# A change to a kernel

A Trainium2 kernel in raw Bass. Each change is traced through the code before it is run; then its result is given, and at the end why.

## The inputs

The reference program's inputs, by name, type and shape:

~~~text
x: float32 [2500, 512]
src: int32 [40000]
dst: int32 [40000]
edge_type_10: int32 [40000]
edge_weight: float32 [40000]
L0_gnn_Wq: float32 [2, 512, 512]
L0_gnn_bq: float32 [2, 512]
L0_gnn_Wk: float32 [2, 512, 512]
L0_gnn_bk: float32 [2, 512]
L0_gnn_Wv: float32 [2, 512, 512]
L0_gnn_bv: float32 [2, 512]
L0_gnn_Ws: float32 [2, 512, 512]
L0_gnn_bs: float32 [2, 512]
L0_gnn_W1: float32 [512, 1024]
L0_gnn_b1: float32 [1024]
L0_gnn_W2: float32 [1024, 512]
L0_gnn_b2: float32 [512]
L0_gnn_ln_g: float32 [512]
L0_gnn_ln_b: float32 [512]
~~~

## The kernel

This version passes the check below. Parts that the changes do not touch are left out, as marked.

~~~python
import concourse.bass as bass
from concourse import mybir
from contextlib import ExitStack
F32 = mybir.dt.float32
F32R = mybir.dt.float32r
U8 = mybir.dt.uint8
BF16 = mybir.dt.bfloat16
I32 = mybir.dt.int32
ALU = mybir.AluOpType
ACT = mybir.ActivationFunctionType
AX = mybir.AxisListType
P = 128
NODES, EDGES, C, HEADS, LAYERS = 2500, 40000, 512, 8, 2
HID = 2 * C
D = C // HEADS
# ... lines 16 to 18 left out
ROWS = BLOCKS * P
TPS = 2
# ... lines 21 to 23 left out
FINE = FINE_ROWS + BLOCKS - 1
FINE_GROUPS = -(-FINE // P)
FINE_TABLE = FINE_GROUPS * P
SCORE_STEPS = -(-FINE // TPS)
STEPS = SCORE_STEPS
TILES = STEPS * TPS
# ... lines 30 to 33 left out
HALF = 8
TAIL = SCORE_STEPS % HALF
BODY = 2 * HALF
USES = BODY + 1
HALVES = -(-STEPS // HALF)
LISTED = HALVES * HALF
MIXED = -(-STEPS // BODY)
LONE = BLOCKS + BLOCKS % 2
RING, V_RING = HALF, BODY
# ... lines 43 to 46 left out
HOT_STEPS, HOTS = 2, 4
# ... lines 48 to 57 left out
BIG = 1e30
PAD_DST = 1 << 20
EPS = 1e-5
assert TILES == FINE and LISTED * TPS <= SCORED and LONE // TPS <= STEPS // BODY
assert SCORED <= FINE_TABLE and SCORED == -(-SCORE_STEPS // HALF) * HALF * TPS
# ... lines 63 to 66 left out
class Phase:
    def __init__(self, nc, stack, tag):
        self.nc, self.stack, self.tag, self.sems = nc, stack, tag, []
    def sb(self, name, shape, dt=F32):
        return self.stack.enter_context(self.nc.sbuf_tensor(f"{self.tag}_{name}", shape, dt))
    def ps(self, name, shape):
        return self.stack.enter_context(self.nc.psum_tensor(f"{self.tag}_{name}", shape, F32))
    def sem(self, name):
        self.sems.append(self.nc.alloc_semaphore(f"{self.tag}_{name}"))
        return self.sems[-1]
# ... lines 77 to 79 left out
def chain(eng, sem):
    count = [0]
    def link(ins):
        count[0] += 1
        ins.then_inc(sem, 1)
        eng.wait_ge(sem, count[0])
# ... lines 86 to 92 left out
        ph = Phase(nc, stack, "const")
# ... lines 94 to 118 left out
def first_keys(nc, k):
    with ExitStack() as stack:
        ph = Phase(nc, stack, "keys0")
# ... lines 122 to 131 left out
        split_at = (w_k, k.wq, k.w_v, k.w_skip)
        bias_rows = (k.bq, k.bv, k.bs)
        half = lambda i: slice(i * KC // 2, (i + 1) * KC // 2)
# ... lines 135 to 137 left out
        count, start = ph.sb("count", [P, BLOCKS + 1]), ph.sb("start", [P, BLOCKS + 1])
        start_i, stop = ph.sb("start_i", [P, BLOCKS + 1], I32), ph.sb("stop", [P, BLOCKS])
        rows_i = ph.sb("rows_i", [P, BLOCKS], I32)
        first, size, begins, ends_at = (ph.sb(n, [P, BLOCKS]) for n in ("first", "size", "begins", "ends_at"))
        share, share_first, share_begins, share_ends = (ph.sb(n, [P, 2, BLOCKS]) for n in
                                                        ("share", "share_first", "share_begins", "share_ends"))
        passed, rank, place, order = (ph.sb(n, [P, BLOCKS]) for n in ("passed", "rank", "place", "order"))
        pairs, pairs_i = ph.sb("pairs", [P, 1]), ph.sb("pairs_i", [P, 1], I32)
        before, sizes_before = ph.sb("before", [P, BLOCKS, BLOCKS]), ph.sb("sizes_before", [P, 2, BLOCKS, BLOCKS])
# ... lines 147 to 209 left out
        MIXED_GROUP = P // TPS // BODY
# ... lines 211 to 214 left out
        with nc.Block(no_gpsimd_drain=True) as block:
            @block.sync
            def _(sp):
# ... lines 218 to 225 left out
                for b in range(BLOCKS):
# ... lines 227 to 241 left out
                    sp.dma_start(k.k_d[b * P:(b + 1) * P, :], k_out[:, b % KS, :]).then_inc(k_stored[b % KS], 16)
# ... lines 243 to 261 left out
            def _(pool):
                pool.wait_ge(w_hi, 1)
                nc.gpsimd.tensor_tensor(k.wq[1][:], raw[:, 1], k.wq[0][:].bitcast(F32), ALU.subtract).then_inc(w_lo, 1)
                nc.gpsimd.memset(k.edge[:], 0.0).then_inc(edge_cleared, 1)
                pool.wait_ge(rows_known, 1)
                for g in range(FINE_GROUPS):
                    at = bass.IndirectOffsetOnAxis(ap=row_i[1][:, g:g + 1], axis=0)
                    nc.gpsimd.indirect_dma_start(fine_src_i[:, g, :], None,
                                                 k.src.rearrange("r (t e) -> (r t) e", e=P), at).then_inc(fine_in, 16)
                    nc.gpsimd.indirect_dma_start(fine_dst_i[:, g, :], None,
                                                 k.dst.rearrange("(r e) -> r e", e=P), at).then_inc(fine_in, 16)
                pool.wait_ge(rows_known, 2)
                for g in range(FINE_GROUPS):
                    at = bass.IndirectOffsetOnAxis(ap=row_i[0][:, g:g + 1], axis=0)
                    nc.gpsimd.indirect_dma_start(src_i[:, g, :], None,
                                                 k.src.rearrange("r (t e) -> (r t) e", e=P), at).then_inc(edges_in, 16)
                    nc.gpsimd.indirect_dma_start(sdst_i[:, g, :], None,
# ... lines 279 to 287 left out
            def _(pe):
                def turn(b):
# ... lines 290 to 296 left out
                def turn_tables():
# ... lines 298 to 301 left out
                    for which, table in enumerate((fine_src, key)):
                        for g in range(FINE_GROUPS):
                            last = nc.tensor.transpose(fine_pair(which, g), table[:, g, :], k.ident[:])
                    last.then_inc(tables_turned, 1)
                def turn_steps():
# ... lines 307 to 309 left out
                    for i in range(2):
                        for g in range(FINE_GROUPS):
# ... lines 312 to 314 left out
                            nc.tensor.matmul(mixed_ps[:, i, g * m:(g + 1) * m], of_entry[0][:, g, i:i + 1],
                                             k.ident[:, 1:P:TPS * BODY], start=True, stop=True)
                    for which, table in enumerate((src_f, local)):
                        for g in range(FINE_GROUPS):
                            last = nc.tensor.transpose(pair(which, g), table[:, g, :], k.ident[:])
# ... lines 320 to 339 left out
                turn(0)
                turn(1)
# ... lines 342 to 346 left out
                for b in range(1, BLOCKS):
                    if b + 1 < BLOCKS:
                        turn(b + 1)
# ... lines 350 to 353 left out
                    if b == 1:
                        pe.wait_ge(counted, 1)
                        nc.tensor.matmul(small[:, 0:BLOCKS + 1], k.ones[:], count[:], start=True, stop=True).then_inc(summed, 1)
# ... lines 357 to 365 left out
            def _(act):
# ... lines 367 to 381 left out
                def take_sources():
                    act.wait_ge(tables_turned, 1)
                    for g in range(FINE_GROUPS):
                        at = listed(g, SCORED)
                        last = nc.scalar.copy(k.src_t[:, at], fine_pair(0, g)[:, 0:at.stop - at.start])
# ... lines 387 to 390 left out
                def take_step_sources():
                    act.wait_ge(steps_turned, 1)
                    for g in range(FINE_GROUPS):
                        at = listed(g, SCORED)
                        nc.scalar.copy(k.step_src[:, at], pair(0, g)[:, 0:at.stop - at.start])
# ... lines 396 to 426 left out
            def _(dve):
# ... lines 428 to 447 left out
                def count_below(first, stop):
                    for b in range(first, stop):
                        last = v.tensor_scalar(below[:, b, :], dst_f[:], float(b * P), 0.0, ALU.is_lt, ALU.add,
                                               accum_out=count[:, b:b + 1])
                    return last
                SHIFT = P.bit_length() - 1
                def sizes():
# ... lines 455 to 460 left out
                    link(v.tensor_copy(first[:], rows_i[:]))
# ... lines 462 to 464 left out
                    link(v.tensor_tensor(size[:], stop[:], first[:], ALU.subtract))
# ... lines 466 to 494 left out
                def tiles_of_places():
# ... lines 496 to 498 left out
                    v.tensor_tensor(of_block[1][:, 1, :], first[:], begins[:], ALU.subtract)
# ... lines 500 to 502 left out
                def lone_tiles():
# ... lines 504 to 507 left out
                    v.tensor_copy(share_first[:, 1], first[:])
                    link(v.tensor_tensor(share[:, 0], size[:], share[:, 1], ALU.subtract))
                    v.tensor_tensor(share_first[:, 0], first[:], share[:, 1], ALU.add)
# ... lines 511 to 522 left out
                def entries_of_steps():
                    m = TPS * BODY
# ... lines 525 to 538 left out
                def rows_of_steps():
# ... lines 540 to 544 left out
                    link(v.tensor_tensor(sizes_before[:, 0, 0, :], begins[:], first[:], ALU.subtract))
# ... lines 546 to 679 left out
                    if 1 <= b < BLOCKS - 1:
                        low_part(b + 1)
                    take_keys(b)
                    between(b)
        ph.give_back()
def side_product(nc, out, xt, w, bias, ones, c, n):
    if c == KC:
        return nc.tensor.matmul(out, ones, bias, start=False, stop=True)
    a, b = ((0, 0), (0, 1), (1, 0))[n]
# ... lines 689 to 708 stand in the diff
        for turn in range(turns):
            gather_half(turns * it + turn, turn, it)
    for turn in range(halves % turns):
        gather_half(halves // turns * turns + turn, turn, halves // turns)
    if steps % HALF:
        gather_half(halves, halves % turns, halves // turns, steps % HALF)
def score(nc, k, layer):
    with ExitStack() as stack:
        ph = Phase(nc, stack, f"score{layer}")
# ... lines 718 to 721 left out
        rows = in_work(RING * TPS * C).rearrange("p (r t n) -> p r t n", t=TPS, n=C)
        prod = in_work(PRODS * TPS * C).rearrange("p (r t n) -> p r t n", t=TPS, n=C)
        index = in_work(2 * HALF * TPS).bitcast(I32).rearrange("p (q n) -> p q n", q=2)
# ... lines 725 to 739 left out
        gathered_before = [layer * -(-(SCORE_STEPS - r) // RING) for r in range(RING)]
        first_index, index_ready = ph.sem("first_index"), ph.sem("index_ready")
        asked = ph.sem("asked")
        local_in = [ph.sem(f"local_in{i}") for i in range(LOCALS)]
        squared, hot_ready, q_ready = ph.sem("squared"), ph.sem("hot_ready"), ph.sem("q_ready")
        multiplied, dve_summed = ph.sem("multiplied"), ph.sem("dve_summed")
# ... lines 746 to 748 left out
        v_product, v_done, v_stored = ph.sem("v_product"), ph.sem("v_done"), ph.sem("v_stored")
        skip_product, skip_done, skip_stored = ph.sem("skip_product"), ph.sem("skip_done"), ph.sem("skip_stored")
        if later:
            w_raw_in = [ph.sem("w_raw_in0"), ph.sem("w_raw_in1")]
            w_hi, w_lo = ph.sem("w_hi"), ph.sem("w_lo")
            matrices, split_at = (k.Wv, k.Ws), (k.w_v, k.w_skip)
        FULL = (BLOCKS - 1) // 2
        PAIRS = HALF // HOT_STEPS
        assert FULL * 2 + 1 == BLOCKS - 1 and SCORE_STEPS == BLOCKS * HALF + TAIL and TAIL % HOT_STEPS == 0 and 2 < TAIL < HALF
# ... lines 758 to 765 stand in the diff
                for s in range(EARLY):
                    for t in range(TPS):
                        at = bass.IndirectOffsetOnAxis(ap=k.step_src[:, s * TPS + t:s * TPS + t + 1], axis=0)
                        nc.gpsimd.indirect_dma_start(k.v_ring[:, s, t, :], None, k.v_d, at).then_inc(k.v_in[s], 16)
            @block.sync
            def _(sp):
                def load_local(pair, slot):
                    sp.dma_start(local[:, slot, :], k.local_d[bass.ds(sp.snap(pair * PAIR), PAIR)].partition_broadcast(P)
                                 ).then_inc(local_in[slot], 16)
# ... lines 775 to 789 left out
                def run_half(half, q, skip_before, place, next_place, now_base):
# ... lines 791 to 803 left out
                    if place is not None:
                        node = first_node(place)
                        sp.wait_ge(v_done, half + 2)
                        sp.dma_start(k.v_d[bass.ds(node, P), :], v_out[:]).then_inc(v_stored, 16)
# ... lines 808 to 827 left out
                sp.dma_start(k.v_d[bass.ds(node, P), :], v_out[:]).then_inc(v_stored, 16)
                run_half(1, 1, 1, 2, 3, True)
                with sp.Fori(1, FULL) as it:
# ... lines 831 to 843 left out
            def _(pe):
                pe.sem_inc(q_ready, RING)
                def product(item, u, half):
                    which, i = item // SIDE, item % SIDE
                    c, n = (KC, 0) if i == SIDE - 1 else (i // 3, i % 3)
                    out, w, done = ((new_q, k.wq, q_product), (new_v, k.w_v, v_product), (new_skip, k.w_skip, skip_product))[which]
# ... lines 850 to 862 left out
                def body(it, sides):
                    for h in range(len(sides)):
                        half = 2 * it + h
                        u = 1 - h
                        items = {"all": range(OUTS * SIDE), "rest": range(SIDE, OUTS * SIDE), None: ()}[sides[h]]
                        for s in range(HALF if len(sides) == 2 else TAIL):
                            n = BODY * it + HALF * h + s
                            if s * TPS % HALF == 0:
                                places = eight_values(nc, mybir.EngineType.PE, k.place_row, HALF * TPS * half + s * TPS, BLOCKS - 1)
                            if s % HOT_STEPS == 0:
                                pe.wait_ge(hot_ready, PAIRS * half + s // HOT_STEPS + 1)
                            if s == Q_BY and sides[h] == "all":
                                pe.wait_ge(q_split, half + 2)
                            pe.wait_ge(multiplied, n + RING - 1)
                            for t in range(TPS):
                                parts = q[:, bass.ds(places[s * TPS % HALF + t] * (2 * C), 2 * C)]
                                e = (s % HOT_STEPS * TPS + t) * P
                                for part in range(2):
                                    last = nc.tensor.matmul(q_ps[s % 2][:, t, :], hot[:, s // HOT_STEPS % 2, e:e + P],
                                                            parts[:, part * C:(part + 1) * C], start=part == 0, stop=part == 1)
                            last.then_inc(q_ready, 1)
                            for i in range(s * PER_STEP, (s + 1) * PER_STEP):
                                if i < len(items):
                                    if i == 0:
                                        pe.wait_ge(xt_in[u], 16 * (it + h + 1))
                                    product(items[i], u, half)
                pe.wait_ge(xt_in[0], 16)
                for i in range(SIDE):
                    c, n = (KC, 0) if i == SIDE - 1 else (i // 3, i % 3)
                    last = side_product(nc, new_q[:], xt[:, 0], k.wq, k.bias[0:2, :], k.ones[0:2, :].bitcast(F32R), c, n)
                last.then_inc(q_product, 1)
                pe.wait_ge(q_split, 1)
                with pe.Fori(0, FULL) as it:
                    body(it, ("all", "all"))
                body(FULL, ("all", "rest"))
                body(FULL + 1, (None,))
            @block.vector
            def _(dve):
                def multiply(step, s, times):
                    dve.wait_ge(k.k_in[s % RING], 16 * TPS * (gathered_before[s % RING] + times))
                    dve.wait_ge(q_ready, step)
                    dve.wait_ge(dve_summed, step)
                    nc.vector.tensor_tensor(prod[:, s % PRODS], q_ps[s % 2][:], rows[:, s % RING], ALU.mult
                                            ).then_inc(multiplied, 1)
                def add_up(n, step, s):
                    dve.wait_ge(multiplied, step)
                    nc.vector.tensor_reduce(
                        k.edge[:, bass.ds(n * TPS + 1, TPS), :],
                        prod[:, s % PRODS].rearrange("p t (h d) -> p t h d", d=D), AX.X, ALU.add
# ... lines 912 to 920 left out
                sources = k.src_t
                dve.sem_inc(index_ready, 1)
                dve.sem_inc(multiplied, RING)
                dve.sem_inc(dve_summed, PRODS + RING)
# ... lines 925 to 931 left out
                def body(it, sides, weights=False):
                    for h in range(len(sides)):
                        half = 2 * it + h
                        n = BODY * it + HALF * h
                        ends = len(sides) == 1
                        steps = TAIL if ends else HALF
                        step = None
                        for s in range(steps):
                            before, step = step, dve.snap(n + (s + RING + 1))
                            multiply(step, s, half + 1)
                            if s == 0 and not ends:
                                nc.vector.tensor_copy(index[:, 1 - h, :], sources[:, bass.ds((half + 1) * HALF * TPS, HALF * TPS)]
                                                      ).then_inc(index_ready, 1)
                            if weights and h == 0 and s in (0, 2):
                                weight_low(s // 2)
                            if s > 0:
                                add_up(n + s - 1, before, s - 1)
                            if s == 1 and sides[h][0]:
                                take_skip(half)
                            if s == 3 and sides[h][1]:
                                q_low(half + 1)
                        add_up(n + steps - 1, step, steps - 1)
                q_low(0)
                body(0, ((False, True), (True, True)), later)
                with dve.Fori(1, FULL) as it:
                    body(it, ((True, True), (True, True)))
                body(FULL, ((True, True), (True, False)))
                body(FULL + 1, ((True, False),))
            @block.scalar
            def _(act):
# ... lines 962 to 968 left out
                def one_hot(pair, part, slot, times):
                    act.wait_ge(local_in[part], 16 * times)
                    nc.scalar.activation(hot[:, slot, :], local[:, part, :], ACT.Square, bias=k.iota_col[:, 0:1], scale=-1.0
                                         ).then_inc(squared, 1)
                    act.wait_ge(squared, pair + 1)
                    nc.scalar.activation(hot[:, slot, :], hot[:, slot, :].bitcast(F32), ACT.Relu, bias=k.ones[:, 0:1], scale=-1.0
# ... lines 975 to 985 left out
                def body(it, sides, weights=False):
                    ends = len(sides) == 1
                    for s in range(TAIL if ends else BODY):
                        half = 2 * it + s // HALF
                        n = BODY * it + s
                        if s % HOT_STEPS == HOT_STEPS - 1 and not (ends and s >= TAIL - 2 * HOT_STEPS + 1):
                            ahead = s % HALF // HOT_STEPS + 2
                            act.wait_ge(multiplied, n + RING + 1)
                            one_hot(PAIRS * half + ahead, ahead % LOCALS, ahead % 2, half + ahead // LOCALS + 1)
                        if weights and s == 0:
                            weight_high(1)
                        if s % HALF == 2 and sides[s // HALF][0]:
                            q_hi(half + 1)
                        if s % HALF == (6 if sides[s // HALF][0] else 3) and sides[s // HALF][1]:
                            take_v(half)
                if later:
                    body(0, ((True, True), (True, True)), True)
                with act.Fori(1 if later else 0, FULL) as it:
                    body(it, ((True, True), (True, True)))
                body(FULL, ((True, True), (False, True)))
                body(FULL + 1, ((False, False),))
    return ph
def soften_collect(nc, k, layer, scored):
    more = layer + 1 < LAYERS
    with ExitStack() as stack:
        ph = Phase(nc, stack, f"coll{layer}")
        ph.sb("rows_room", [P, V_RING, TPS, C])
        rows = k.v_ring
# ... lines 1014 to 1017 left out
        TURNS = 2 * V_RING // HALF
        index = ph.sb("index", [P, TURNS, HALF * TPS], I32)
# ... lines 1020 to 1029 left out
        with ExitStack() as early:
            fwd, bwd = (early.enter_context(nc.sbuf_tensor(f"coll{layer}_{n}", [P, SLOTS], F32)) for n in ("fwd", "bwd"))
        if more:
# ... lines 1033 to 1042 left out
            matrices, split_at = (k.Wk, k.Wq), (w_k, k.wq)
# ... lines 1044 to 1047 left out
        n_sums = 2 if more else 3
        sums = [banks[:, 2 * i:2 * i + 2, 0:AGG // 2] for i in range(n_sums)]
        sum_slots = [u % n_sums for u in range(USES)]
        def uses_since(u):
            return next(d for d in range(1, USES + 1) if sum_slots[(u - d) % USES] == sum_slots[u])
        def uses_before(half):
            return USES * (half // 2) + half % 2 * (HALF + 1)
        out_ps, xt_ps = [banks[:, 4, :], banks[:, 5, :]], banks[:, 6, :]
        e_ps = banks[:, 7, 0:2 * HALF * TPS * HEADS].rearrange("p (u t h) -> p u t h", u=2, h=HEADS)
        iota_ps = banks[:, 7, 512 - P:512]
        sorted_out, turned, minus_known = ph.sem("sorted_out"), ph.sem("turned"), ph.sem("minus_known")
        PIECES = (range(0, 8), range(8, CT))
        ends_ready, ends_turned = ph.sem("ends_ready"), ph.sem("ends_turned")
        carry_ready, carry_turned = ph.sem("carry_ready"), ph.sem("carry_turned")
        first_met, max_known, others_in = ph.sem("first_met"), ph.sem("max_known"), ph.sem("others_in")
        less_max, raised, back, steps = ph.sem("less_max"), ph.sem("raised"), ph.sem("back"), ph.sem("steps")
# ... lines 1064 to 1069 stand in the diff
        hot_ready, ev_dve, ev_act = ph.sem("hot_ready"), ph.sem("ev_dve"), ph.sem("ev_act")
        squared = ph.sem("squared")
        summed, added = ph.sem("summed"), ph.sem("added")
        e_taken, e_placed = ph.sem("e_taken"), ph.sem("e_placed")
        if more:
            raw_in = [ph.sem("raw_in0"), ph.sem("raw_in1")]
            w_hi, w_lo = ph.sem("w_hi"), ph.sem("w_lo")
            rows_in, rows_high, rows_split, rows_put = (ph.sem(n) for n in ("rows_in", "rows_high", "rows_split", "rows_put"))
            skip_in, x_steps, x_ready, x_turned = (ph.sem(n) for n in ("skip_in", "x_steps", "x_ready", "x_turned"))
            hi_ready, lo_ready, product, k_taken = (ph.sem(n) for n in ("hi_ready", "lo_ready", "product", "k_taken"))
# ... lines 1080 to 1085 stand in the diff
            pure = (j + 1) * (TILES - lone) // (BLOCKS * TPS)
            return pure + next(n for n in range(lone // TPS + 1) if n == lone // TPS or BODY * n - n >= pure)
        assert all(steps_by(j, lone) <= HALF * (j + READY) for j in range(BLOCKS - 1) for lone in range(0, LONE + 1, TPS))
        assert all(BODY * (j // 2) < HALF * (j + READY) for j in range(BLOCKS))
        scores = k.edge[:, 1:SCORED + 1, :].rearrange("p (c g) h -> p g c h", g=CT)
        flat = lambda x: x[:].rearrange("p h c -> p (h c)")
        flip = lambda x: x[:, ::-1]
        QUART = 4
        QUARTS = -(-CT // QUART)
        back_bank = lambda n: big[:, n % 4 * 512:(n % 4 + 1) * 512]
        BY_ACT = QUARTS - 4
        def quarter(n):
            m = min(QUART, CT - n * QUART)
            return (scores[:, n * QUART:n * QUART + m],
                    back_bank(n)[:, 0:m * P].rearrange("p (g c h) -> p g c h", g=m, h=HEADS))
        def wait_from(eng, sem, count):
            if not isinstance(count, int) or count > 0:
                eng.wait_ge(sem, count)
        def node_block(eng, j):
            return eng.value_load(order_up[0:1, bass.ds(j, 1)], min_val=0, max_val=BLOCKS - 1)
# ... lines 1106 to 1114 stand in the diff
                for i in range(2):
                    sp.dma_start(others[i][:], k.others_d[i]).then_inc(others_in, 16)
                def load(half, turn):
                    sp.dma_start(index[:, turn, :], k.step_src[:, bass.ds(half * n, n)]).then_inc(index_in[turn], 16)
                def load_when_free(half, turn, times=None):
                    count = USES + uses_before(turn - (TURNS - 1))
                    sp.wait_ge(ev_dve, count if times is None else 2 * USES * times + count)
                    load(half, turn % TURNS)
                def load_raw(m, i):
# ... lines 1124 to 1136 left out
                def store_k(j, u):
                    node = first_node(j)
                    sp.wait_ge(k_taken, j + 1)
                    sp.dma_start(k.k_d[bass.ds(node, P), :], k_out[:, u, :]).then_inc(k_stored[u], 16)
                def blocks_in(half, turn, times=None):
                    if times is not None:
                        load_when_free(half + (TURNS - 1), turn + TURNS - 1, times)
                    elif half + TURNS - 1 < HALVES:
                        load_when_free(half + TURNS - 1, half + TURNS - 1)
                    store_xt(half - (READY + 1), (turn + READY + 1) % 2)
                    if times is not None or half >= READY + 2:
                        store_k(half - (READY + 2), (turn + READY) % 2)
                    load_skip(half - (READY - 1))
                for turn in range(TURNS - 1):
                    sp.sem_inc(index_in[turn], 16)
                sp.wait_ge(first_index, 1)
                load(TURNS - 1, TURNS - 1)
                if not more:
                    with sp.Fori(1, HALVES // TURNS) as it:
                        for turn in range(TURNS):
                            load_when_free(TURNS * it + turn, turn, it)
                    for half in range(HALVES // TURNS * TURNS, HALVES):
                        load_when_free(half, half)
                else:
# ... lines 1161 to 1179 left out
                    with sp.Fori(1, 4) as it:
                        for turn in range(4):
                            blocks_in(4 * it + turn, turn, it)
# ... lines 1183 to 1193 left out
            def _(pe):
# ... lines 1195 to 1222 left out
                def turn(j):
# ... lines 1224 to 1237 left out
                def body(it, turns, products, n_steps=BODY):
                    for s in range(n_steps):
                        h = s // HALF
                        if s % HOT_STEPS == 0:
                            pe.wait_ge(hot_ready, BODY // HOT_STEPS * it + s // HOT_STEPS + 1)
                        step = pe.snap(USES * it + (s + 2 + USES))
                        pe.wait_ge(ev_dve, step)
                        pe.wait_ge(ev_act, step)
                        for t in range(TPS):
                            u = t if s == 0 else s + 1
                            if s == 0 or t == 0:
                                if s > 0 and uses_since(u) == n_sums:
                                    pe.wait_ge(added, step)
                                else:
                                    pe.wait_ge(added, USES * it + (u + 1 + USES + n_sums - uses_since(u)))
                            m = hot[:, s // HOT_STEPS % HOTS, (s % HOT_STEPS) * TPS + t, :]
                            for part in range(2):
                                last = nc.tensor.matmul(sums[sum_slots[u]][:, part, :], m,
                                                        ev[:, s % EVS, t, part * AGG // 2:(part + 1) * AGG // 2],
                                                        start=s == 0 or t == 0, stop=s == 0 or t == TPS - 1)
                            if s == 0 or t == TPS - 1:
                                last.then_inc(summed, 1)
                        if products[h]:
                            each = 2 if n_steps == BODY else -(-SIDE // n_steps)
                            key_product(2 * it + h - (READY + 1), (h + READY + 1) % 2,
                                        range(each * (s % HALF), min(each * (s % HALF) + each, SIDE)))
                        if turns[h] and s % HALF == 5:
                            turn(2 * it + h - READY)
                if not more:
                    with pe.Fori(0, LOOPS) as it:
                        body(it, (False, False), (False, False))
                    body(LOOPS, (False,), (False,), LAST_STEPS)
                else:
                    body(0, (False, False), (False, False))
                    body(1, (True, True), (False, True))
                    body(2, (True, True), (True, True))
                    with pe.Fori(3, LOOPS) as it:
                        body(it, (True, True), (True, True))
                    body(LOOPS, (True,), (True,), LAST_STEPS)
                    key_product(BLOCKS - 2, 0, range(SIDE - KC))
                    turn(BLOCKS - 1)
# ... lines 1279 to 1281 left out
            def _(dve):
                dve.sem_inc(ev_dve, USES)
                link = chain(dve, steps)
                v = nc.vector
                scan = lambda out, flags, data, first: v.tensor_tensor_scan(out, flags, data, first, ALU.add, ALU.max)
# ... lines 1287 to 1292 left out
                first = -BIG
                for n, piece in enumerate(PIECES):
                    at = slice(piece[0] * P, (piece[-1] + 1) * P)
                    dve.wait_ge(turned, n + 1)
                    link(scan(fwd[:, at], before[:, at], big[:, at], first))
                    first = fwd[:, at.stop - 1:at.stop]
# ... lines 1299 to 1327 left out
                        v.scalar_tensor_tensor(bwd[:, at], others[1][:, at], carry_col[:, 1:2], bwd[:, at], ALU.add, ALU.max
                                               ).then_inc(max_known, 1)
                def one_hot(pair, slot):
                    n = HOT_STEPS * TPS
                    nc.vector.tensor_tensor(hot[:, slot], iota_ps.unsqueeze(1).to_broadcast([P, n, P]),
                                            local_now[:, bass.ds(pair * n, n)].unsqueeze(2).to_broadcast([P, n, P]),
                                            ALU.is_equal).then_inc(hot_ready, 1)
                def place_e(half, u):
                    dve.wait_ge(e_taken, half + 1)
                    nc.vector.tensor_copy(e_ps[:, u], e_now[:, u]).then_inc(e_placed, 1)
# ... lines 1338 to 1347 stand in the diff
                    return k.work[:, bass.ds(node_block * AGG, AGG)]
                def add(it, u, own):
                    at = block_sums(own).rearrange("p (b n) -> p b n", b=2)
                    dve.wait_ge(summed, USES * it + (u + EVS + 1))
                    dve.wait_ge(added, USES * it + (u + USES + n_sums))
                    nc.vector.tensor_tensor(at, at, sums[sum_slots[u]], ALU.add).then_inc(added, 1)
                def weight_low(m, i):
                    dve.wait_ge(w_hi, 2 * m + i + 1)
                    hi, lo = (part[:, half_rows(i)] for part in split_at[m])
                    v.tensor_tensor(lo, raw[:, i], hi.bitcast(F32), ALU.subtract).then_inc(w_lo, 1)
# ... lines 1358 to 1360 left out
                def assemble(j, own, part):
# ... lines 1362 to 1366 left out
                    elif part == 1:
                        dve.wait_ge(x_steps, 3 * j + 2)
                        wait_from(dve, x_turned, j)
                        v.tensor_tensor(x[:].rearrange("p (h d) -> p h d", h=HEADS), sums_at.rearrange("p (h d) -> p h d", h=HEADS),
                                        inv[:].unsqueeze(2).to_broadcast([P, HEADS, D]), ALU.mult).then_inc(x_steps, 1)
# ... lines 1372 to 1379 left out
                dve.sem_inc(added, USES + n_sums)
                if more:
# ... lines 1382 to 1394 left out
                def body(it, blocks, weights, n_steps=BODY):
                    last = n_steps < BODY
                    for s in range(n_steps):
                        n = BODY * it + s
                        h, at = s // HALF, s % HALF
                        if not (last and s >= n_steps - 2):
                            weigh(n + 2, (s + 2) % BODY, it + (s + 2) // V_RING + 1, 2 * it + (s + 2) // HALF)
                        if at == 0:
                            owners = eight_values(nc, mybir.EngineType.DVE, k.block_row, n, BLOCKS - 1)
                        if s == 0:
                            add(it, 0, owners[0])
                            add(it, 1, dve.value_load(k.mixed_block[0:1, bass.ds(it, 1)], min_val=0, max_val=BLOCKS - 1))
                        else:
                            add(it, s + 1, owners[at])
                        if at == 5 and not last:
                            place_e(2 * it + h + 1, 1 - h)
                        if weights and at in (2, 4):
                            weight_low(h, at // 2 - 1)
                        if weights and s == 6:
                            rows_low()
                        if blocks[h]:
                            j = 2 * it + h - READY
                            if at == 1:
                                dve.wait_ge(added, USES * it + (uses_before(h) + USES + n_sums))
                                own = node_block(dve, j)
                                assemble(j, own, 0)
                            if at in (2, 3):
                                assemble(j, own, at - 1)
# ... lines 1423 to 1429 stand in the diff
                    body(0, (False, False), True)
                    body(1, (True, True), False)
                    with dve.Fori(2, LOOPS) as it:
                        body(it, (True, True), False)
                    body(LOOPS, (True,), False, LAST_STEPS)
                    j = BLOCKS - 1
                    dve.wait_ge(added, USES * LOOPS + LAST_STEPS + 1 + USES + n_sums)
                    own = node_block(dve, j)
                    for part in range(3):
# ... lines 1439 to 1441 left out
            def _(act):
                act.sem_inc(ev_act, USES)
# ... lines 1444 to 1447 left out
                def other_entry(body):
                    return act.value_load(k.mixed_score[0:1, bass.ds(body, 1)], min_val=0, max_val=SCORED)
                first_entries, first_other = entries(0), other_entry(0)
                for n in range(QUARTS + 1):
                    if n < QUARTS:
                        at = slice(n * QUART * P, min((n + 1) * QUART, CT) * P)
                        act.wait_ge(less_max, n + 1)
                        nc.scalar.activation(bwd[:, at], big[:, at], ACT.Exp, scale=float(D) ** -0.5).then_inc(raised, 1)
# ... lines 1456 to 1465 left out
                def one_hot(pair, it, s):
                    if s > 1:
                        act.wait_ge(summed, USES * it + (s + EVS))
                    else:
                        act.wait_ge(summed, USES * it + EVS)
                    slot, n = (s // HOT_STEPS + HOTS - 1) % HOTS, HOT_STEPS * TPS
                    for i in range(n):
                        ins = nc.scalar.activation(hot[:, slot, i, :], k.iota_row[:], ACT.Square, bias=local_now[:, bass.ds(pair * n + i, 1)], scale=-1.0)
                    ins.then_inc(squared, 1)
                    act.wait_ge(squared, pair - (HOTS - 2))
                    nc.scalar.activation(hot[:, slot], hot[:, slot], ACT.Relu, bias=k.ones[:, 0:1], scale=-1.0).then_inc(hot_ready, 1)
# ... lines 1477 to 1491 left out
                def body(it, highs, takes, weights, n_steps=BODY):
                    last = n_steps < BODY
                    for s in range(n_steps):
                        h, at = s // HALF, s % HALF
                        half = 2 * it + h
                        if at == 0:
                            act.wait_ge(e_taken, half + 1)
                        act.wait_ge(summed, USES * it + (s + EVS - 2 if s >= EVS else s + EVS - 3))
                        nc.scalar.activation(ev[:, s % EVS, :, C:AGG], e_now[:, h, at * TPS:(at + 1) * TPS, :], ACT.Copy
                                             ).then_inc(ev_act, 2 if s == 0 else 1)
                        pair = s // HOT_STEPS
                        if s % HOT_STEPS == HOT_STEPS - 1 and not (last and pair + HOTS - 1 >= n_steps // HOT_STEPS):
                            one_hot(BODY // HOT_STEPS * it + (pair + HOTS - 1), it, s)
                        if at == 1 and not last:
                            wait_from(act, e_placed, half)
                            next_entries = entries(half + 1)
                        if 1 <= at <= 4 and not last:
                            for i in (2 * at - 2, 2 * at - 1):
                                if h == 1 and i == 0:
                                    take_two(next_entries[0], other_entry(it + 1))
                                else:
                                    take_e(1 - h, i, next_entries[i])
                        if weights and at in (1, 3):
                            weight_high(h, at // 2)
                        if weights and s == 5:
                            rows_up()
                        if highs[h] and at == 0:
                            high_part(half - (READY + 1), (h + READY + 1) % 2, 16 * (it - 2 + h))
                        if takes[h] and at == 2:
                            take_k(half - (READY + 2), (h + READY) % 2, 16 * (it - 2))
# ... lines 1522 to 1528 left out
                if not more:
                    with act.Fori(0, LOOPS) as it:
                        body(it, none, none, False)
                    body(LOOPS, none, none, False, LAST_STEPS)
                else:
                    body(0, none, none, True)
                    body(1, (False, True), none, False)
                    body(2, (True, True), (True, True), False)
                    with act.Fori(3, LOOPS) as it:
                        body(it, (True, True), (True, True), False)
                    body(LOOPS, (True,), (True,), False, LAST_STEPS)
# ... lines 1540 to 1546 left out
        if more:
            ph.give_back(scored)
def finish(nc, k):
    GB = 4
    GROUPS = BLOCKS // GB
    GN = GB * P
    ZS = 4
    with ExitStack() as stack:
        ph = Phase(nc, stack, "mlp")
# ... lines 1556 to 1594 left out
        with nc.Block() as block:
            @block.sync
            def _(sp):
                def load_skip(g):
                    if g > 0:
                        sp.wait_ge(skip_free, g)
                    rows = k.skip_d[LAYERS - 1][g * GN:(g + 1) * GN, :]
                    sp.dma_start(skip[:], rows.rearrange("(i p) c -> p i c", p=P)).then_inc(skip_in, 16)
                def load_enc(g):
                    if g > 0:
                        sp.wait_ge(enc_free, g)
                    rows = k.x[g * GN:(g + 1) * GN, :]
                    sp.dma_start(enc[:], rows.rearrange("(i p) c -> p i c", p=P)).then_inc(enc_in, 16)
                def store(b):
                    sp.wait_ge(out_ready, b + 1)
                    rows = min(P, NODES - b * P)
                    sp.dma_start(k.out[b * P:b * P + rows, :], z[0:rows, b % ZS, :]).then_inc(stored[b % ZS], 16)
# ... lines 1612 to 1666 left out
            def _(dve):
# ... lines 1668 to 1679 left out
                def first_norms(g):
                    par = g % 2
                    group = k.work[:, GB * g * AGG:GB * (g + 1) * AGG].rearrange("p (i n) -> p i n", n=AGG)
                    by_head = lambda t: t.rearrange("p i (h d) -> p i h d", d=D)
# ... lines 1684 to 1689 left out
                    after(mark(v.tensor_tensor(by_head(y[:, par]), by_head(group[:, :, 0:C]),
                                               inv[:].unsqueeze(3).to_broadcast([P, GB, HEADS, D]), ALU.mult)))
# ... lines 1692 to 1844 left out
            def _(pe):
                def turn(g, i):
# ... lines 1847 to 1892 left out
                for i in range(GB):
                    turn(0, i)
                for g in range(GROUPS):
                    hidden(g)
                    for i in range(GB):
                        result(g, i)
                        if g + 1 < GROUPS and i in (1, 2):
                            turn(g + 1, 2 * i - 2)
                            turn(g + 1, 2 * i - 1)
def graph_attention(nc, x, src, dst, Wq, bq, Wk, bk, Wv, bv, Ws, bs, W1, b1, W2, b2, ln_g, ln_b, out):
# ... lines 1903 to 1906 left out
    k.k_d, k.v_d = (nc.dram_tensor(n, [ROWS, C], F32).ap() for n in ("k_rows", "v_rows"))
    k.skip_d = [nc.dram_tensor(f"skip_rows{layer}", [ROWS, C], F32).ap() for layer in range(LAYERS)]
# ... lines 1909 to 1912 left out
    with ExitStack() as stack:
        ph = Phase(nc, stack, "all")
# ... lines 1915 to 1918 left out
        with ExitStack() as graph:
            gr = Phase(nc, graph, "graph")
            k.src_t, k.place_row = gr.sb("src_t", [P, SCORED], I32), gr.sb("place_row", [1, SCORED], I32)
            k.step_src, k.local_t = gr.sb("step_src", [P, SCORED], I32), gr.sb("local_t", [P, SCORED], U8)
# ... lines 1923 to 1927 left out
            k.wq = [gr.sb(f"wq_{part}", [P, KC, C], F32R) for part in ("hi", "lo")]
            k.bias = gr.sb("bias", [P, C], F32R)
            k.k_in = [gr.sem(f"k_in{i}") for i in range(RING)]
            k.v_in = [gr.sem(f"v_in{i}") for i in range(V_RING)]
            k.marks_out, k.fresh_in = gr.sem("marks_out"), gr.sem("fresh_in")
            k.edge = gr.sb("edge", [P, SCORED + 2, HEADS])
            for layer in range(LAYERS):
                with ExitStack() as weights:
                    of_layer = Phase(nc, weights, f"layer{layer}")
                    with ExitStack() as early:
                        k.v_ring = early.enter_context(nc.sbuf_tensor(f"v_ring{layer}", [P, V_RING, TPS, C], F32))
# ... lines 1939 to 1946 left out
def kernel(**inputs):
# ... lines 1948 to 1960 left out
    args = {n: nc.dram_tensor(f"in_{n}", a.shape, mybir.dt.from_np(a.dtype), kind="ExternalInput").ap()
# ... lines 1962 to 1966 left out
~~~

## The check

Each version is built for the chip and then run in the instruction-level simulator with its race detector on. The run must end, and the outputs must be finite and agree with the reference within bounds. A version can fail by a data race, a semaphore race, a deadlock, NaN or inf, wrong values, a read of memory that it has not written, or a refusal by the build. The simulator fills memory that was never written with NaN and refuses most reads of bytes that still belong to an earlier tile. The race detector takes semaphore waits and drains, with what follows from them, as order. Queue order serves between TensorE's matmuls and transposes, except in the row-tile case below; on another engine it does not order a compute instruction's write after an earlier compute instruction's read, whatever the distance. It also counts as data races, when nothing orders them, two engines on one PSUM bank and 32-partition quadrant, reads included; two matmuls from different row tiles of one tiling mode into one bank and quadrant; and two Pool instructions in which different Q7 cores both read or both write the same 16 partitions, the cores being counted from each operand's start partition. A wait on an engine's compute instruction covers its earlier compute instructions. Most reads of SBUF or PSUM bytes last written under another tensor's name are refused, padding included.

## Change 1, to the kernel above

~~~diff
--- before.py
+++ after.py
@@ -689,20 +689,22 @@
     return nc.tensor.matmul(out, xt[:, a, c, :], w[b][:, c, :], start=c == 0 and n == 0, stop=False)
 def gather_rows(nc, k, pool, table, rows, sources, index, held, first_index, wait_index, asked, arrived, rows_used, used, steps, begun=0):
     n = HALF * TPS
-    ring = len(arrived)
-    turns = 2 * ring // HALF
+    turns = index.shape[1]
     halves = steps // HALF
     nc.gpsimd.tensor_copy(index[:, 0:held, :], sources[:, 0:held * n].rearrange("p (h n) -> p h n", n=n)).then_inc(first_index, 1)
     pool.wait_ge(first_index, 1)
     def gather_half(half, turn, times, n_steps=HALF):
         wait_index(half, turn, times)
         for s in range(n_steps):
-            pool.wait_ge(rows_used, used(half, turn, times, s))
+            count = used(half, turn, times, s)
+            if not isinstance(count, int) or count > 0:
+                pool.wait_ge(rows_used, count)
             pool.sem_inc(asked, 1)
-            slot = (HALF * turn + s) % ring
+            first = isinstance(times, int) and times == 0
             for t in range(TPS):
                 at = bass.IndirectOffsetOnAxis(ap=index[:, turn, s * TPS + t:s * TPS + t + 1], axis=0)
-                nc.gpsimd.indirect_dma_start(rows[:, slot, t, :], None, table, at).then_inc(arrived[slot], 16)
+                nc.gpsimd.indirect_dma_start(rows(HALF * turn + s, first)[:, t, :], None, table, at
+                                             ).then_inc(arrived(HALF * turn + s, first), 16)
     for turn in range(begun, turns if begun else 0):
         gather_half(turn, turn, 0)
     with pool.Fori(1 if begun else 0, halves // turns) as it:
@@ -758,8 +760,8 @@
         with nc.Block(no_gpsimd_drain=True) as block:
             @block.gpsimd
             def _(pool):
-                gather_rows(nc, k, pool, k.k_d, rows, k.src_t[:], index, 1, first_index,
-                            lambda half, turn, times: pool.wait_ge(index_ready, half + 1), asked, k.k_in, multiplied, lambda half, turn, times, s: HALF * half + s + 1, SCORE_STEPS)
+                gather_rows(nc, k, pool, k.k_d, lambda n, first: rows[:, n % RING], k.src_t[:], index, 1, first_index,
+                            lambda half, turn, times: pool.wait_ge(index_ready, half + 1), asked, lambda n, first: k.k_in[n % RING], multiplied, lambda half, turn, times, s: HALF * half + s + 1, SCORE_STEPS)
                 pool.wait_ge(v_stored, 16 * (BLOCKS + 1))
                 pool.wait_ge(v_product, BLOCKS)
                 pool.wait_ge(skip_product, BLOCKS)
@@ -1064,6 +1066,7 @@
         e_act, e_dve, cleared = ph.sem("e_act"), ph.sem("e_dve"), ph.sem("cleared")
         gathered_before = [layer * -(-(STEPS - r) // V_RING) for r in range(V_RING)]
         first_index = ph.sem("first_index")
+        head_in = [ph.sem(f"head_in{i}") for i in range(0 if more else 4)]
         index_in = [ph.sem(f"index_in{i}") for i in range(TURNS)]
         asked = ph.sem("asked")
         tables_up = ph.sem("tables_up")
@@ -1080,6 +1083,18 @@
             xt_stored, k_stored = ([ph.sem(f"{n}{u}") for u in range(2)] for n in ("xt_stored", "k_stored"))
         LOOPS = STEPS // BODY
         LAST_STEPS = STEPS % BODY
+        HEAD = 0 if more else 4
+        def in_head(n, first):
+            return first and V_RING <= n < V_RING + HEAD
+        def slot_of(n, first):
+            return n % V_RING if first and n < V_RING else (n - HEAD) % V_RING
+        def slot_rows(n, first):
+            if in_head(n, first):
+                i = n - V_RING
+                return k.wq[i // 2][:, i % 2 * TPS:(i % 2 + 1) * TPS, :].bitcast(F32)
+            return rows[:, slot_of(n, first)]
+        def arrival(n, first):
+            return head_in[n - V_RING] if in_head(n, first) else k.v_in[slot_of(n, first)]
         READY = 2
         assert HALVES == 2 * LOOPS + 1 == BLOCKS - 1 + READY and LAST_STEPS < HALF and LAST_STEPS % HOT_STEPS == 0
         def steps_by(j, lone):
@@ -1106,9 +1121,15 @@
         with nc.Block(no_gpsimd_drain=True) as block:
             @block.gpsimd
             def _(pool):
-                gather_rows(nc, k, pool, k.v_d, rows, k.step_src[:], index, TURNS - 1, first_index,
-                            lambda half, turn, times: pool.wait_ge(index_in[turn], 16 * (times + 1)), asked, k.v_in, ev_dve,
-                            lambda half, turn, times, s: 2 * USES * times + uses_before(turn) + s + 2 - turn % 2, STEPS, 1)
+                def weighed(half, turn, times, s):
+                    at = 2 * USES * times + uses_before(turn) + s + 2 - turn % 2
+                    if isinstance(half, int) and half * HALF + s >= V_RING and half * HALF + s < 2 * V_RING + HEAD:
+                        n = half * HALF + s - V_RING - HEAD
+                        at = 0 if n < 0 else USES + USES * (n // BODY) + n % BODY + 2
+                    return at
+                gather_rows(nc, k, pool, k.v_d, slot_rows, k.step_src[:], index, TURNS - 1, first_index,
+                            lambda half, turn, times: pool.wait_ge(index_in[turn], 16 * (times + 1)), asked, arrival, ev_dve,
+                            weighed, STEPS, 1)
             @block.sync
             def _(sp):
                 n = HALF * TPS
@@ -1338,10 +1359,16 @@
                 def weigh(n, s, times, half):
                     if s % HALF == 0:
                         dve.wait_ge(e_placed, half + 1)
-                    dve.wait_ge(k.v_in[s % V_RING], 16 * TPS * (gathered_before[s % V_RING] + times))
+                    first = isinstance(n, int) and n < 2 * V_RING
+                    at = n if first else s
+                    if in_head(at, first):
+                        dve.wait_ge(head_in[at - V_RING], 16 * TPS)
+                    else:
+                        slot = slot_of(at, first)
+                        dve.wait_ge(k.v_in[slot], 16 * TPS * (gathered_before[slot] + times - (s < HEAD and not first)))
                     nc.vector.tensor_tensor(
                         ev[:, s % EVS, :, 0:C].rearrange("p t (h d) -> p t h d", d=D),
-                        rows[:, s % V_RING].rearrange("p t (h d) -> p t h d", d=D),
+                        slot_rows(at, first).rearrange("p t (h d) -> p t h d", d=D),
                         e_ps[:, s // HALF, s % HALF * TPS:(s % HALF + 1) * TPS, :].unsqueeze(3).to_broadcast([P, TPS, HEADS, D]),
                         ALU.mult).then_inc(ev_dve, 2 if s == 0 else 1)
                 def block_sums(node_block):
@@ -1423,7 +1450,9 @@
                             if at == 7 or s == n_steps - 1:
                                 low_part(j, (h + READY) % 2)
                 if not more:
-                    with dve.Fori(0, LOOPS) as it:
+                    body(0, (False, False), False)
+                    body(1, (False, False), False)
+                    with dve.Fori(2, LOOPS) as it:
                         body(it, (False, False), False)
                     body(LOOPS, (False,), False, LAST_STEPS)
                 else:
~~~

### Trace

1. Hunks.
- `gather_rows`: `turns` comes from `index.shape[1]`. `rows` and `arrived` become calls of `(HALF * turn + s, first)`. The `rows_used` wait is left out when the count is the int 0.
- Score call: lambdas over `rows`, `k.k_in`.
- `head_in`: four semaphores, last layer only.
- Helpers: `HEAD`, `in_head`, `slot_of`, `slot_rows`, `arrival`. Steps 16 to 19 of the last layer go to `k.wq`, and later steps shift by four slots of `k.v_ring`.
- Collect call: `weighed` gives the `ev_dve` count.
- `weigh`: reads the slot and semaphore so chosen.
- Vector loop, last layer: bodies 0 and 1 are unrolled, and the loop starts at 2.

2. Constants. 2500 nodes give BLOCKS 20. The assert `SCORE_STEPS == BLOCKS * HALF + TAIL`, with `2 < TAIL < HALF` and TAIL even, leaves TAIL 4 or 6, so 164 or 166 steps. 40000 edges make 313 rows of 128, and 313 + 19 = 332 tiles, so 166 steps. HALVES 21, LOOPS 10, LAST_STEPS 6, TURNS 4, USES 17.

3. Score call. Does anything change there? `index` is `"p (q n) -> p q n", q=2`, so `turns` is 2, as 2 * 8 // 8 was. The slot is `(8*turn+s) % 8` as before. The count `HALF * half + s + 1` is at least 1 or a register value, so every wait stays. `rows[:, n % RING]` is [P, 2, 512], then `[:, t, :]` is [P, 512]. Unchanged in effect.

4. Layer 0 collect, HEAD 0. `in_head` is never true and `slot_of` is n % 16. For half 2, `weighed` gives 17 + s + 2, and the old form 17 + s + 2. For half 3 it gives 17 + 8 + s + 2, and the old form 26 + s + 1. Equal. In `weigh`, `s < HEAD` is false, so `times - False` leaves the count as it was.

5. Last-layer slots at the gather. `begun` is 1, so half 0 was fetched in the score phase into slots 0 to 7. Half 1 is n = 8..15, slots 8..15. Half 2 has n = 16..19 in `k.wq` and n = 20..23 in slots 0..3. Half 3 has n = 24..31 in slots 4..11. In the loop `first` is false: turn 0, s 0 gives (0 − 4) % 16 = 12, and true step 32 gives (32 − 4) % 16 = 12. Tail half 20, times 5, gives slots 12..15, 0, 1 for steps 160..165. The map is consistent, since 32 is a multiple of 16.

6. Is a slot refilled before it was read? Weighing step m brings `ev_dve` to 17 + 17·(m//16) + m%16 + 2, because `ev_dve` starts at USES and step 0 of a body adds 2. Step 20 has n = 0, count 19, which is weighing of step 0, the last reader of slot 0. Step 31 has n = 11, count 30, which is step 11. Step 32 keeps 34 + 0 + 0 + 2 = 36, which is step 16; slot 12 was last read by step 12, earlier on the same engine, and a wait covers the earlier ones. Step 36 waits 40, step 20, the last reader of slot 0. Step 160 waits 172, step 144, the previous user of slot 12. Each overwrite has its wait.

7. Arrival counts in `weigh`. Steps 0..15: `first`, own slot, times 1. Steps 16..19: `head_in`, two gathers of 16 each, wait 32. Steps 20..31: slots 0..11, times 2, the second filling. Steps 32 and 33 are called from unrolled body 1 with n an int not below 32, so `first` is false: slots 12, 13, times 3 − 1 = 2, second filling. Step 36: slot 0, times 3, third filling. Step 162: slot 14, times 11 − 1 = 10; its fillings are 14, 34, 50, ..., 162, ten in all. Step 164: slot 0, times 11; 0, 20, 36, ..., 164 are eleven. `gathered_before[slot]` is indexed by the physical slot, and layer 0 filled slots by n % 16, so the base holds.

8. Can a later filling meet an earlier wait? Step 36 starts only after step 20 is weighed, and the vector engine met its wait for step 20 before that. The two gathers of one step share a semaphore, but only the full 32 is awaited. The Trainium skill on DMA says the full increment is what proves landing, and that is the value used. No semaphore race.

9. The new memory. `k.wq[i // 2][:, i % 2 * TPS:(i % 2 + 1) * TPS, :].bitcast(F32)` covers four disjoint [P, 2, 512] pieces of two [P, 4, 512] tensors, KC being C // 128 = 4. Table and destination are both F32, so no cast occurs. `weigh` reads the pieces under the same name, after `head_in`. The tensor belongs to `gr`, which outlives the layers.

10. Who still reads `k.wq`? In the score phase TensorE reads it in the q products, the last in half 18 of `"all"`; `"rest"` skips q. Pool issues `pool.wait_ge(v_product, BLOCKS)` after its gathers; TensorE's v products total 2·9 + 2 = 20, the last after every q product. So Pool is past all reads before it enters the collect block. In that block the lines naming `k.wq` as a weight stand under `more`, and `weight_low` is called only with `weights` true. Lines 1014 to 1047 are partly left out; no printed line uses `k.wq` otherwise in the last layer.

11. Index lists. Could a list be overwritten while a gather reads it? Half 6 goes to list 2 after 34 + 17 + (−8) = 43, which is weighing of step 23. That weighing follows `head_in` for 16..19 and `v_in` for 20..23, so all gathers of half 2 are complete. Half 7: 51, step 31. Closed.

12. Deadlock. Steps 16..19 need only `index_in[2]`, given at the start. Step 20 needs step 0 weighed, whose rows came from the score phase. Vector step 16 needs gathers that Pool issues with no further wait. No cycle.

13. Unrolled bodies. With `it` 0 or 1, `bass.ds(it, 1)`, `eight_values` and the counts are ints, as in the `more` branch's `body(0, ...)`. `weights` and `blocks` are false. The start of `weigh` for steps 0 and 1 is left out; its first argument now matters, and the call in `body` passes the step there.

14. Legality. The vector operand is an F32 view in SBUF beside `e_ps` in PSUM, one PSUM input. Whether the builder objects to an F32 write into memory also used as float32r is not stated in the Trainium skill; every F32R read comes earlier. No SBUF is added. The last layer gains four semaphores but lacks the larger `more` group, such as `rows_in` to `k_taken`.

15. Weighing. No printed line yields a fault. The riskiest access is the gather into `k.wq`, closed by `pool.wait_ge(v_product, BLOCKS)` before it and `dve.wait_ge(head_in[at - V_RING], 16 * TPS)` after it. What remains is a left-out use of `k.wq`, or a builder check. The forecast is a pass.

Verdict before the run: it passes the check (chance of passing: 83 in 100).

### Result

The version passed the check. It also gave the right result on a Trainium2 chip.

## Why change 1 passed

A near version failed with a data race:

~~~text
RaceCondition: Single-core race (core 0)
WRITE(v_ring1) without proper synchronization with prior op WRITE(v_ring1) that updates graph_v_in0 to 656, but this WRITE only waited on graph_v_in0 >= 640. Both are SDMA packets (numbered per (queue, engine) ring, over the whole run, in the order their producers registered them): prior is packets on SWDGE queue 0 (qPoolDynamic) engines 0,1,2,3,4,5,6,7,8,9,10,11,12,13,14,15 (#1304 on engine 0); current is packets on SWDGE queue 0 (qPoolDynamic) engines 0,1,2,3,4,5,6,7,8,9,10,11,12,13,14,15 (#1328 on engine 0): same ring (engine 0), but no packet from #1304 up to (not including) #1328 carries  [cut]
[cut]
~~~

From that version to this one:

~~~diff
--- before.py
+++ after.py
@@ -701,5 +701,5 @@
                 pool.wait_ge(rows_used, count)
             pool.sem_inc(asked, 1)
-            first = isinstance(half, int)
+            first = isinstance(times, int) and times == 0
             for t in range(TPS):
                 at = bass.IndirectOffsetOnAxis(ap=index[:, turn, s * TPS + t:s * TPS + t + 1], axis=0)
~~~

The easiest place to break was the last-layer tail. `gather_half(halves, halves % turns, halves // turns, steps % HALF)` passes ints there too: half 20, turn 0, times 5. The changed line `first = isinstance(times, int) and times == 0` makes `first` false, so `slot_of` sends steps 160 to 165 to slots 12 to 15, 0 and 1. Step 160 waits for `ev_dve` 172, the weighing of step 144, which was the last reader of slot 12.

The near version had `first = isinstance(half, int)`. That is true in the tail, so step 160 (n = 0) went to slot 0, still under the wait of 172. Slot 0 was last filled for step 148, whose weighing gives 176. By step 144 the vector engine had waited on slot 0 only for step 132: 32 * (11 + 9) = 640. The first gather of step 148 raises the semaphore to 656. These are the message's two numbers, so the pair is step 148's write and, likely, step 160's.

The rule is the Trainium skill's DMA page: the same queue or engine does not order two DMAs, and a completion wait must. The message applies it to two writes on one ring.

The trace in hindsight. Step 5 decided it, by working out the tail with `first` false, together with step 6, which paired step 160's 172 with step 144. Steps 6 and 7 recount: 19, 30, 36, 40 and 172, and ten fillings of slot 14. Step 15 ranked the gather into `k.wq` as riskiest, while the near version's fault lay in the tail's `first`, which step 5 had already closed. Step 2's 332 tiles rest partly on left-out lines; step 13 leaves the start of `weigh` for steps 0 and 1 unseen. Step 14's doubt about an F32 write into float32r memory is settled for this kernel by the build and the run, and step 10's left-out lines showed no fault.

To carry over. When a ring's slot map differs on the first trip, check that the flag choosing it is false in the unrolled tail as well, and that each refill's wait covers the last reader of the slot actually chosen.
